# A change to a kernel

A Trainium2 kernel in raw Bass. Each change is traced through the code before it is run; then its result is given, and at the end why.

## The inputs

From the reference program:

~~~python
kernel_name = 'mk_lm_tower_d2_tok_ids1024_r4_85170c'
~~~

The reference program's inputs, by name, type and shape:

~~~text
x: int32 [8, 1024]
L0_tok_embed_table: float32 [64, 256]
L0_tok_conv_w: float32 [256, 256, 4]
L0_tok_conv_b: float32 [256]
L0_tok_norm_w: float32 [256]
L0_attn_conv_w: float32 [512, 256, 3]
L0_attn_conv_b: float32 [512]
L0_attn_in_w: float32 [512, 512]
L0_attn_in_b: float32 [512]
L0_attn_A_log: float32 [512, 16]
L0_attn_Dskip: float32 [512]
L0_attn_dt_w: float32 [512, 512]
L0_attn_dt_b: float32 [512]
L0_attn_Bp_w: float32 [16, 512]
L0_attn_Bp_b: float32 [16]
L0_attn_Cp_w: float32 [16, 512]
L0_attn_Cp_b: float32 [16]
L0_attn_out_w: float32 [256, 512]
L0_attn_out_b: float32 [256]
L0_ffn_gate_W: float32 [256, 4]
L0_ffn_gate_b: float32 [4]
L0_ffn_W1: float32 [4, 256, 256]
L0_ffn_b1: float32 [4, 256]
L0_ffn_g1: float32 [4, 256]
L0_ffn_be1: float32 [4, 256]
L0_ffn_W2: float32 [4, 256, 256]
L0_ffn_b2: float32 [4, 256]
L0_ffn_g2: float32 [4, 256]
L0_ffn_be2: float32 [4, 256]
L1_attn_W_qkv: float32 [256, 768]
L1_attn_W_o: float32 [256, 256]
L1_ffn_tile_sigs: float32 [8, 32]
L1_ffn_W: float32 [8, 256, 256]
L1_ffn_b: float32 [8, 256]
~~~

## The kernel

This version passes the check below. Parts that the changes do not touch are left out, as marked.

~~~python
from contextlib import ExitStack
import numpy as np
import concourse.bass as bass
from concourse import mybir
ALU = mybir.AluOpType
ACT = mybir.ActivationFunctionType
F32 = mybir.dt.float32
BF16 = mybir.dt.bfloat16
I32 = mybir.dt.int32
AX_X = mybir.AxisListType.X
P = 128
B = 8
S = 1024
D = 256
NT = S // P
DC = D // P
HALF = 512
NH = S // HALF
VOCAB = 64
TAPS = 4
E = 512
EC = E // P
NS = 16
K3 = 3
NE = 4
HEADS = 16
DH = 16
QUADS = HEADS // 4
TILES = 8
# ... lines 30 to 35 left out
        self.sem, self.per_batch, self.start = sem, per_batch, start
    def at(self, b, n):
        return b * self.per_batch + (n + self.start)
class Chain:
    def __init__(self, eng, signal, base):
        self.eng, self.sem, self.base, self.n = eng, signal.sem, base, 0
    def step(self, ins):
        self.n += 1
        ins.then_inc(self.sem, 1)
# ... lines 45 to 48 left out
PROB_GROUPS = [(i, max(half * HALF, i * P), (half + 1) * HALF - max(half * HALF, i * P), i * P >= half * HALF)
               for half in range(NH) for i in range(NT) if i * P < (half + 1) * HALF]
def by_heads(groups, banks):
    units = []
    for group in groups:
        size = banks * (2 if group[2] <= HALF // 2 else 1)
        units += [(*group, tuple(range(j, j + size))) for j in range(0, 4, size)]
    return units
MAX_UNITS = by_heads(MAX_GROUPS, 1)
PROB_UNITS = by_heads(PROB_GROUPS, 2)
# ... lines 59 to 67 stand in the diff
Q_PARTS = (0, 0, 1, 1, 0, 2)
K_PARTS = (0, 1, 0, 1, 2, 0)
STACK = DH * len(Q_PARTS)
SHIFT = 3
BIAS_ROWS = 96
TILES_IN_SCAN = EC * NS
RING = 4
LEAD = 2
POOL_STATES = ()
SCAN_TILES = [(k // NS, k % NS) for k in range(TILES_IN_SCAN)]
BY_POOL = [n in POOL_STATES for c, n in SCAN_TILES]
def made_before(k, by_pool):
    return sum(made == by_pool for made in BY_POOL[:k])
# ... lines 81 to 88 stand in the diff
    return 0 if k < SINGLE else k % 2
def turn_plan(g):
    plan = []
    for n in range(UNITS + LAG):
# ... lines 93 to 113 left out
def build(nc, a, out):
    with ExitStack() as ctx:
        def sb(name, shape, dt=F32):
            return ctx.enter_context(nc.sbuf_tensor(name, shape, dt))
        def signal(name, per_batch=0, start=0):
            return Signal(ctx.enter_context(nc.semaphore(name)), per_batch, start)
        ident = sb("ident", [P, P])
# ... lines 121 to 124 left out
        ones_bf = sb("ones_bf", [BIAS_ROWS, P], BF16)
# ... lines 126 to 135 left out
        dt_b = sb("dt_b", [P, EC])
        bc_w = sb("bc_w", [P, EC, 2 * NS])
        bc_b = sb("bc_b", [2 * NS, 1])
# ... lines 139 to 144 stand in the diff
        bias = sb("bias", [BIAS_ROWS, 2 * NE + 1, D], BF16)
        g1 = sb("g1", [P, NE, DC])
        be1 = sb("be1", [P, NE, DC])
        g2 = sb("g2", [P, NE, D])
        be2 = sb("be2", [NE, D])
        w_o = sb("w_o", [P, DC, D])
        route = sb("route", [P, NT, TILES])
# ... lines 152 to 180 left out
        buf_decay = sb("buf_decay", [P, EC * S])
        buf_scan = sb("buf_scan", [P, 4 * S])
# ... lines 183 to 211 left out
        delta = buf_delta[:, :].rearrange("p (c s) -> p c s", c=EC)
        du = buf_du[:, :].rearrange("p (c s) -> p c s", c=EC)
        y = buf_y[:, :].rearrange("p (c s) -> p c s", c=EC)
        scan = buf_scan[:, :].rearrange("p (c s) -> p c s", c=RING)
# ... lines 216 to 226 left out
        gate_T = buf_du[0:NE, 12 * D:12 * D + S]
        half_w = 2 * S
        stack = [[part.bitcast(BF16).rearrange("p (j s) -> p j s", j=4)
                  for part in (buf[:, 0:half_w], buf[:, half_w:])] for buf in (buf_u, buf_y, buf_delta)]
        w_qk = buf_y[:, 0:half_w].rearrange("p (c n m) -> p c n m", c=DC, n=8)
        head_rot = buf_scan[:, 0:2 * S].rearrange("p (r s) -> p r s", r=2)
        plain = buf_decay[:, 0:half_w].rearrange("p (r s) -> p r s", r=2)
# ... lines 234 to 240 stand in the diff
        y_tok = xn
        c_dram = nc.dram_tensor("c_rows_dram", (NS, S), F32, kind="Internal").ap()
        qk_dram = nc.dram_tensor("qk_parts", (4, SHIFT, P, S), BF16, kind="Internal").ap()
        ps = ctx.enter_context(nc.psum_tensor("ps", [P, 8, HALF], F32))
        def heads_view(bank, cols, heads):
            if len(heads) == 2:
# ... lines 247 to 251 left out
        def probs_view(slot, cols, heads):
            if len(heads) == 2:
                return probs[:, slot, :, 0:cols]
            return probs[:, slot, :, :].rearrange("p r (h s) -> p (r h) s", h=2)[:, :, 0:cols]
        b_bank = ps[:, 0:2, :].rearrange("p r s -> p (r s)")
        decay = [ps[:, 2 + 2 * r:4 + 2 * r, :].rearrange("p r s -> p (r s)") for r in range(2)]
        y_bank = ps[:, 6:8, :].rearrange("p r s -> p (r s)")
        def tile_bank(i):
            return ps[:, i // 2, (i % 2) * D:(i % 2 + 1) * D]
# ... lines 261 to 286 left out
        u_ready = signal("u_ready", EC * NH)
        dt_mm = signal("dt_mm", EC * NH)
# ... lines 289 to 300 stand in the diff
        b_copied = signal("b_copied", POOL_DRIVES)
        c_saved = signal("c_saved", 16)
        c_in = [signal(f"c_in{r}", 16 * TILES_IN_SCAN // RING) for r in range(RING)]
        decay_ready = signal("decay_ready", TILES_IN_SCAN)
        drive_made = signal("drive_made", DVE_DRIVES)
        drive_pooled = signal("drive_pooled", POOL_DRIVES, start=2)
# ... lines 307 to 313 stand in the diff
        gate_exp = signal("gate_exp", 1)
        gate_ready = signal("gate_ready", 1)
# ... lines 316 to 353 left out
        pv_done = signal("pv_done", UNITS * QUADS)
# ... lines 355 to 358 left out
        route_mm = signal("route_mm", TILES, start=1)
        routed = signal("routed", TILES, start=2)
        h_final = signal("h_final", 1)
        stored = signal("stored", 16, start=1)
# ... lines 363 to 369 stand in the diff
            (ident_bf, a["c_ident_bf"].bitcast(BF16)), (mask_rows, a["c_mask_rows"].bitcast(BF16)), (mask_cols, a["c_mask_cols"].bitcast(BF16)),
            (conv_in_w, a["mix_conv_w"]), (in_w, a["in_w"]), (tok_w, a["tok_conv_w"]), (emb_T, a["emb_T"]),
# ... lines 372 to 375 left out
        def wait_b_used(eng, b, k):
            if BY_POOL[k]:
                eng.wait_ge(b_copied.sem, b_copied.at(b, made_before(k + 1, True)))
            else:
                eng.wait_ge(drive_made.sem, drive_made.at(b, made_before(k + 1, False)))
        def alone(eng):
            eng.sem_inc(passed.sem, 1)
# ... lines 383 to 385 left out
        def _(sp):
# ... lines 387 to 390 left out
            def place_quad(b, g):
                for r, which in enumerate((Q_PARTS, K_PARTS)):
                    for m, t in enumerate(which):
                        src = qk_dram[2 * (g // 2) + r, t].rearrange("(q j d) s -> q d j s", q=2, j=4)[g % 2]
                        sp.dma_start(stack[g % STACKS][r][DH * m:DH * (m + 1), :, :], src).then_inc(placed[g].sem, 16)
            def place_rows(b, g):
                sp.wait_ge(side_read.sem, side_read.at(b, SIDE["rows", g, 0] + 1))
# ... lines 398 to 400 left out
            def load_ids(b):
                for j in range(TAPS):
                    late = TAPS - 1 - j
                    half = slice((j % 2) * VOCAB, (j % 2 + 1) * VOCAB)
# ... lines 405 to 409 left out
            with sp.Fori(0, B) as b:
# ... lines 411 to 416 left out
                sp.dma_start(c_dram, bc_full[NS:2 * NS, :]).then_inc(c_saved.sem, 16)
                sp.wait_ge(c_saved.sem, c_saved.at(b, 16))
                alone(sp)
                for k, (c, n) in enumerate(SCAN_TILES):
                    sp.wait_ge(read_out.sem, read_out.at(b, k + 1 - RING))
                    alone(sp)
                    sp.dma_start(c_rows[:, k % RING, :], c_dram[n].partition_broadcast(P))\
                      .then_inc(c_in[k % RING].sem, 16)
                sp.wait_ge(mix_mm.sem, mix_mm.at(b, NT // 2))
# ... lines 426 to 448 left out
                sp.wait_ge(score_mm.sem, score_mm.at(b, UNITS))
# ... lines 450 to 452 left out
                sp.wait_ge(score_mm.sem, score_mm.at(b, 3 * UNITS))
# ... lines 454 to 460 left out
        def _(pool):
# ... lines 462 to 467 left out
            pool.memset(ones_bf[:, :], 1.0).then_inc(preset.sem, 1)
            pool.memset(bias[:, :, :], 0.0).then_inc(preset.sem, 1)
# ... lines 470 to 474 left out
            with pool.Fori(0, B) as b:
                def pool_drive(k):
                    at = made_before(k, True)
                    pool.wait_ge(b_copied.sem, b_copied.at(b, at + 1))
                    pool.wait_ge(scan_ready.sem, scan_ready.at(b, k + 1 - RING))
                    nc.gpsimd.tensor_tensor(drive[k % RING], du[:, SCAN_TILES[k][0], :], b_rows[:, at % 2, :],
                                            ALU.mult).then_inc(drive_pooled.sem, 1)
                def finish_delta(c, part):
                    if part == 0:
                        pool.wait_ge(sp_ln.sem, sp_ln.at(b, c + 1))
                        nc.gpsimd.tensor_tensor(delta[:, c, :], delta[:, c, :], du[:, c, :],
                                                ALU.add).then_inc(delta_ready.sem, 1)
                    else:
                        pool.wait_ge(delta_ready.sem, delta_ready.at(b, c + 1))
                        nc.gpsimd.tensor_tensor(du[:, c, :], delta[:, c, :], u[:, c, :],
                                                ALU.mult).then_inc(du_rest.sem, 1)
                for k, (c, n) in enumerate(SCAN_TILES):
# ... lines 492 to 495 left out
                    pool.wait_ge(c_in[k % RING].sem, c_in[k % RING].at(b, 16 * (k // RING + 1)))
                    pool.wait_ge(scan_ready.sem, scan_ready.at(b, k + 1))
                    nc.gpsimd.tensor_tensor(scan[:, k % RING, :], scan[:, k % RING, :], c_rows[:, k % RING, :],
                                            ALU.mult).then_inc(read_out.sem, 1)
                pool.wait_ge(mix_mm.sem, mix_mm.at(b, NT // 2))
# ... lines 501 to 505 left out
                for s in range(STEPS):
                    e, p = s // (NT // 2), s % (NT // 2)
                    tiles = slice(2 * p, 2 * p + 2)
                    pool.wait_ge(out_norm.sem, out_norm.at(b, s + 1))
                    nc.gpsimd.tensor_tensor(z2[:, s % 2, :, :], z2[:, s % 2, :, :],
                                            g2[:, e, :].unsqueeze(1).to_broadcast([P, 2, D]),
                                            ALU.mult).then_inc(out_scaled.sem, 1)
# ... lines 513 to 517 left out
                    nc.gpsimd.tensor_tensor(h[:, tiles, :], h[:, tiles, :], z2[:, s % 2, :, :],
                                            ALU.add).then_inc(out_added.sem, 1)
# ... lines 520 to 522 left out
                pool.memset(v_ext[:, :, :], 1.0).then_inc(att_set.sem, 1)
# ... lines 524 to 539 left out
        def _(act):
            act.wait_ge(weights_in.sem, ALL_IN)
            nc.scalar.activation(neg_a[:, :, :], a_log, ACT.Exp).then_inc(prep_act.sem, 1)
            nc.scalar.activation(sign_T, sigs_T, ACT.Sign).then_inc(prep_act.sem, 1)
            for n in range(K3 * DC):
                act.wait_ge(prep_mm.sem, n + 1)
                nc.scalar.activation(conv_in[:, n // DC, n % DC, :], ps[:, n % 4, :],
                                     ACT.Copy).then_inc(prep_act.sem, 1)
            def copy_turned(b, k, p):
                act.wait_ge(ln_turned.sem, ln_turned.at(b, k * 4 + p + 1))
                nc.scalar.activation(xT[:, :, 1 + 2 * P * p:1 + 2 * P * (p + 1)],
                                     ps[:, 6 + p % 2, :].rearrange("p (c s) -> p c s", c=DC),
                                     ACT.Copy).then_inc(xT_ready.sem, 1)
            def root(dst, src, scale, eps, done):
                nc.scalar.activation(dst, src, ACT.Sqrt, bias=eps[:, 0:1], scale=scale).then_inc(done.sem, 1)
            def norm_root(b, norm, p):
                tiles = slice(2 * p, 2 * p + 2)
# ... lines 557 to 566 left out
            with act.Fori(0, B) as b:
                for i in range(NT):
# ... lines 569 to 571 left out
                    if i % 2:
                        act.wait_ge(tok_sq.sem, tok_sq.at(b, i + 1))
                        alone(act)
                        root(tok_rms[:, i - 1:i + 1], square_sum[:, i - 1:i + 1], 1.0 / D, rms_eps, tok_root)
                norm_and_turn(b, 0, 0)
                for n, (c, half) in enumerate(U_ORDER):
# ... lines 578 to 595 stand in the diff
                        nc.scalar.activation(du[:, c, :], delta[:, c, :], ACT.Relu).then_inc(dt_relu.sem, 1)
                    elif part == 1:
                        act.wait_ge(dt_relu.sem, dt_relu.at(b, NH + c))
                        nc.scalar.activation(delta[:, c, :], delta[:, c, :], ACT.Abs).then_inc(dt_abs.sem, 1)
                    elif part == 2:
                        act.wait_ge(dt_abs.sem, dt_abs.at(b, NH + c))
# ... lines 602 to 608 stand in the diff
                    for half in range(NH):
# ... lines 610 to 616 stand in the diff
                def decay_of(k):
                    c, n = SCAN_TILES[k]
                    if n == 0:
# ... lines 620 to 626 stand in the diff
                    nc.scalar.activation(decay[decay_slot(k)], delta[:, c, :], ACT.Exp,
                                         scale=neg_a[:, n, c:c + 1]).then_inc(decay_ready.sem, 1)
                def copy_b(k):
                    at = made_before(k, True)
                    act.wait_ge(b_rows_mm.sem, b_rows_mm.at(b, k + 1))
                    act.wait_ge(drive_pooled.sem, drive_pooled.at(b, at - 1))
                    nc.scalar.activation(b_rows[:, at % 2, :], b_bank, ACT.Copy).then_inc(b_copied.sem, 1)
# ... lines 634 to 648 stand in the diff
                        act.wait_ge(hid_stats.sem, hid_stats.at(b, k + 1))
                        root(exp_dev[:, 0, k % 2, :], exp_mv[:, 0, k % 2, :, 1], 1.0, ln_eps, hid_dev)
                    if k >= 2:
# ... lines 652 to 665 left out
                    if k == 1:
                        act.wait_ge(gate_shift.sem, gate_shift.at(b, 1))
                        nc.scalar.activation(gate[:, :, :], gate[:, :, :], ACT.Exp).then_inc(gate_exp.sem, 1)
                    if k == 2:
                        act.wait_ge(gate_turned.sem, gate_turned.at(b, 1))
                        nc.scalar.activation(gate_T, ps[0:NE, 4:6, :].rearrange("p r s -> p (r s)"),
                                             ACT.Copy).then_inc(gate_T_ready.sem, 1)
# ... lines 673 to 685 left out
                for g in range(QUADS):
                    for k, (i, t0, cols, diag, heads) in enumerate(PROB_UNITS):
                        n = g * UNITS + k
                        act.wait_ge(score_mm.sem, score_mm.at(b, n + 1))
                        if n >= PROBS:
                            act.wait_ge(pv_done.sem, pv_done.at(b, n + 1 - PROBS))
                        nc.scalar.activation(probs_view(n % PROBS, cols, heads),
                                             heads_view(2 + 2 * (n % SLOTS), cols, heads),
                                             ACT.Exp, scale=float(DH) ** -0.5).then_inc(prob_ready.sem, 1)
                        if k + 1 in (HALF_UNITS + 2, UNITS):
                            done = int(k + 1 == UNITS)
                            act.wait_ge(pv_done.sem, pv_done.at(b, g * UNITS + (UNITS if done else HALF_UNITS)))
                            if g > 0:
                                act.wait_ge(side_mm.sem, side_mm.at(b, SIDE["y", g - 1, done] + 1))
                            nc.scalar.activation(y_sum[:, done, :], ps[:, 6 + done, :],
                                                 ACT.Copy).then_inc(y_copied.sem, 1)
# ... lines 702 to 705 left out
        def _(pe):
            mm = nc.tensor.matmul
# ... lines 708 to 732 left out
            pe.wait_ge(prep_dve.sem, PREP_ROUTE)
# ... lines 734 to 738 left out
            pe.wait_ge(prep_dve.sem, PREP_ROUTE + 1)
# ... lines 740 to 754 left out
            with pe.Fori(0, B) as b:
# ... lines 756 to 771 left out
                for n, (f, half) in enumerate(U_ORDER):
                    if n == 2:
                        pe.wait_ge(xT_ready.sem, xT_ready.at(b, 4))
                    if n == 1:
                        turn(b, 0, 0, pairs=(3,))
                    if n >= 4:
                        pe.wait_ge(u_ready.sem, u_ready.at(b, n - 3))
                    for m in range(K3 * DC):
                        k, c = m // DC, m % DC
                        last = mm(ps[:, n % 4, :], conv_in[:, k, c, f * P:(f + 1) * P],
# ... lines 782 to 798 stand in the diff
                    for half in range(NH):
# ... lines 800 to 815 stand in the diff
                pe.wait_ge(bc_split.sem, bc_split.at(b, 1))
                alone(pe)
# ... lines 818 to 857 stand in the diff
                    if k < STEPS:
                        e, p = k // (NT // 2), k % (NT // 2)
# ... lines 860 to 945 left out
                def side_unit(kind, g, k):
# ... lines 947 to 952 left out
                    if kind == "raw":
                        i, s0, cols, diag, heads = MAX_UNITS[k]
# ... lines 955 to 979 left out
                for g in range(QUADS):
                    q, key = stack[g % STACKS]
                    for n in range(UNITS + LAG):
                        if n < UNITS:
                            i, t0, cols, diag, heads = PROB_UNITS[n]
# ... lines 985 to 988 left out
                            if g * UNITS + n >= SLOTS:
                                pe.wait_ge(prob_ready.sem, prob_ready.at(b, g * UNITS + n + 1 - SLOTS))
                            view = heads_view(2 + 2 * ((g * UNITS + n) % SLOTS), cols, heads)
                            for jj, j in enumerate(heads):
                                last = mm(view[:, jj, :], key[0:STACK + SHIFT, j, i * P:(i + 1) * P],
                                          q[0:STACK + SHIFT, j, t0:t0 + cols], start=True, stop=not diag)
                                if diag:
# ... lines 996 to 1015 stand in the diff
                    side_unit(*unit)
                pe.wait_ge(side_read.sem, side_read.at(b, len(SIDE)))
# ... lines 1018 to 1037 left out
        def _(dve):
            tt, ts = nc.vector.tensor_tensor, nc.vector.tensor_scalar
            own = Chain(dve, prep_dve, 0)
# ... lines 1041 to 1046 stand in the diff
            own.step(nc.vector.tensor_reduce(best, pos_scores, AX_X, ALU.max))
            own.step(nc.vector.memset(taken, 0.0))
            own.settle()
            own.step(tt(is_best, pos_scores, best.unsqueeze(2).to_broadcast([P, NT, TILES]), ALU.is_ge))
            own.settle()
            for t in range(TILES):
# ... lines 1053 to 1088 left out
            def layer_norm_phase(b, k, prepare, p):
# ... lines 1090 to 1098 left out
                if p > 0:
# ... lines 1100 to 1103 left out
                    for i in (2 * p - 2, 2 * p - 1):
                        ts(xn[:, i, :], h[:, i, :], mv[:, i, 0:1], rstd[:, i:i + 1], ALU.subtract,
                           ALU.mult).then_inc(ln_norm.sem, 1)
# ... lines 1107 to 1116 left out
            with dve.Fori(0, B) as b:
                dve.wait_ge(trig_in.sem, trig_in.at(b, 16))
                for i in range(NT):
                    dve.wait_ge(tok_mm.sem, tok_mm.at(b, i + 1))
                    tt(rotated[:, i % 2, :], ps[:, i % 2, :], trig[:, i, :], ALU.mult).then_inc(tok_rot.sem, 1)
                    dve.wait_ge(tok_rot.sem, tok_rot.at(b, i + 1))
                    tt(xn[:, i, :], rotated[:, i % 2, 0:D], rotated[:, i % 2, D:2 * D],
                       ALU.add).then_inc(tok_sum.sem, 1)
                dve.wait_ge(stored.sem, stored.at(b, 0))
                alone(dve)
                def scale_tokens(p):
                    tiles = slice(2 * p, 2 * p + 2)
                    dve.wait_ge(tok_root.sem, tok_root.at(b, p + 1))
                    nc.vector.reciprocal(tok_scale[:, tiles], tok_rms[:, tiles]).then_inc(tok_rec.sem, 1)
# ... lines 1131 to 1140 left out
                tt(bc_rest, bc_full, bc_parts[0:2 * NS, :], ALU.subtract)
                dve.drain()
                nc.vector.tensor_copy(bc_part[:, 0:S], bc_rest)
                dve.drain()
                nc.vector.tensor_copy(bc_parts[2 * NS:4 * NS, :], bc_part[:, 0:S])
# ... lines 1146 to 1158 stand in the diff
                    if n == 0 and c > 0:
                        dve.wait_ge(du_rest.sem, du_rest.at(b, c))
                        alone(dve)
# ... lines 1162 to 1178 stand in the diff
                        dve.wait_ge(drive_pooled.sem, drive_pooled.at(b, made_before(k + 1, True)))
                    else:
# ... lines 1181 to 1187 stand in the diff
                        tt(all_h[:, p * HALF:(p + 1) * HALF], all_h[:, p * HALF:(p + 1) * HALF], ps[:, p, :], ALU.add)
                    return add
                layer_norm(b, 1, add_product(mix_mm))
# ... lines 1191 to 1205 left out
                def expert_stage(k):
# ... lines 1207 to 1218 left out
                    if s >= 0:
# ... lines 1220 to 1222 left out
                        tt(exp_rstd[:, 1, s % 2, :], exp_rstd[:, 1, s % 2, :],
                           gate[:, 2 * (s % 4):2 * (s % 4) + 2, s // (NT // 2)], ALU.mult).then_inc(out_gated.sem, 1)
# ... lines 1225 to 1263 left out
                for k in range(2, STEPS + 2):
                    expert_stage(k)
                    if 3 <= k < 3 + NT // 2:
                        p = k - 3
                        dve.wait_ge(be_mm.sem, be_mm.at(b, p + 1))
                        tt(all_h[:, p * HALF:(p + 1) * HALF], all_h[:, p * HALF:(p + 1) * HALF], ps[:, 4 + p % 2, :],
                           ALU.add).then_inc(be_added.sem, 1)
# ... lines 1271 to 1274 left out
                for n in range(4):
# ... lines 1276 to 1280 left out
                    for r, dst in enumerate((plain, swapped)):
                        bank = 4 * (n in (1, 2)) + 2 * r
                        tt(dst[:, n % 2, :], ps[:, bank:bank + 2, :].rearrange("p r s -> p (r s)"),
                           head_rot[:, r, :], ALU.mult).then_inc(qk_turned.sem, 1)
                    dve.wait_ge(qk_turned.sem, qk_turned.at(b, 2 * n + 2))
                    tt(plain[:, n % 2, :], plain[:, n % 2, :], swapped[:, n % 2, :],
                       ALU.add).then_inc(qk_sum.sem, 1)
# ... lines 1288 to 1297 left out
                def side_unit(kind, g, k):
# ... lines 1299 to 1301 left out
                    if kind == "raw":
                        i, s0, cols, diag, heads = MAX_UNITS[k]
# ... lines 1304 to 1311 left out
                    else:
                        y4 = ps[:, bank, :].rearrange("p (i j d) -> p i j d", i=NT // NH, j=4)
                        nc.vector.reciprocal(den_rec[:, k, :, :], y4[:, :, :, DH]).then_inc(den_ready.sem, 1)
                        dve.wait_ge(den_ready.sem, den_ready.at(b, NH * g + k + 1))
                        tiles = slice(k * (NT // NH), (k + 1) * (NT // NH))
                        tt(y_tok[:, tiles, 4 * DH * g:4 * DH * (g + 1)].rearrange("p i (j d) -> p i j d", j=4),
                           y4[:, :, :, 0:DH], den_rec[:, k, :, :].unsqueeze(3).to_broadcast([P, NT // NH, 4, DH]),
                           ALU.mult).then_inc(side_read.sem, 1)
# ... lines 1320 to 1347 left out
                with dve.Fori(0, TILES // 2) as m:
                    for k in range(2):
                        dve.wait_ge(route_mm.sem, route_mm.at(b, k + 1) + m * 2)
                        for i in range(NT):
                            last = nc.vector.scalar_tensor_tensor(
                                h[:, i, :], ps[:, 4 * k + i // 2, (i % 2) * D:(i % 2 + 1) * D],
                                route[:, i, bass.ds(m * 2 + k, 1)], h[:, i, :], ALU.mult, ALU.add)
                        last.then_inc(routed.sem, 1)
# ... lines 1356 to 1362 stand in the diff
    def bf16_bits(x):
        return (np.ascontiguousarray(x, f32).view(np.uint32) >> 16).astype(np.uint16)
    c = {}
    c["c_ident"] = np.eye(P, dtype=f32)
    c["c_ident_bf"] = bf16_bits(np.eye(P))
    later = np.triu(np.ones((P, P), bool), 1)
# ... lines 1369 to 1375 left out
    both = np.concatenate([np.cos(emb), np.sin(emb) * sign], axis=1).astype(f32)
    c["c_trig"] = both.reshape(NT, P, 2 * D).transpose(1, 0, 2).copy()
    half = DH // 2
# ... lines 1379 to 1381 left out
    rows = np.stack([np.concatenate([cos, cos]), np.concatenate([-sin, sin])], axis=1)
# ... lines 1383 to 1394 left out
def layouts(i):
    def chunks(w):
# ... lines 1397 to 1400 left out
    both = np.concatenate([np.arange(D), swap])
# ... lines 1402 to 1410 left out
    r["in_w"] = chunks(i["L0_attn_in_w"].T)
    r["in_b"] = column(i["L0_attn_in_b"])
    r["dt_w"] = chunks(i["L0_attn_dt_w"].T)
    r["dt_b"] = column(i["L0_attn_dt_b"])
    r["bc_w"] = chunks(np.concatenate([i["L0_attn_Bp_w"], i["L0_attn_Cp_w"]]).T)
    r["bc_b"] = np.concatenate([i["L0_attn_Bp_b"], i["L0_attn_Cp_b"]])[:, None]
# ... lines 1417 to 1422 stand in the diff
    r["g1"] = i["L0_ffn_g1"].reshape(NE, DC, P).transpose(2, 0, 1)
    r["be1"] = i["L0_ffn_be1"].reshape(NE, DC, P).transpose(2, 0, 1)
    r["g2"], r["be2"] = i["L0_ffn_g2"], i["L0_ffn_be2"]
    w = np.stack([i["L0_ffn_W1"], i["L0_ffn_W2"]]).reshape(2, NE, DC, P, D)
    r["w_moe"] = w.transpose(3, 0, 1, 2, 4).reshape(P, -1)
    r["w_route"] = i["L1_ffn_W"].transpose(0, 2, 1).reshape(TILES, DC, P, D).transpose(2, 0, 1, 3).reshape(P, -1)
# ... lines 1429 to 1432 left out
    cols = np.concatenate([r0 * D + order[c * P:(c + 1) * P]
# ... lines 1434 to 1450 left out
~~~

## The check

Each version is built for the chip and then run in the instruction-level simulator with its race detector on. The run must end, and the outputs must be finite and agree with the reference within bounds. A version can fail by a data race, a semaphore race, a deadlock, NaN or inf, wrong values, a read of memory that it has not written, or a refusal by the build. The simulator fills memory that was never written with NaN and refuses most reads of bytes that still belong to an earlier tile. The race detector takes semaphore waits and drains, with what follows from them, as order. Queue order serves between TensorE's matmuls and transposes, except in the row-tile case below; on another engine it does not order a compute instruction's write after an earlier compute instruction's read, whatever the distance. It also counts as data races, when nothing orders them, two engines on one PSUM bank and 32-partition quadrant, reads included; two matmuls from different row tiles of one tiling mode into one bank and quadrant; and two Pool instructions in which different Q7 cores both read or both write the same 16 partitions, the cores being counted from each operand's start partition. A wait on an engine's compute instruction covers its earlier compute instructions. Most reads of SBUF or PSUM bytes last written under another tensor's name are refused, padding included.

## Change 1, to the kernel above

~~~diff
--- before.py
+++ after.py
@@ -59,9 +59,10 @@
 RAW = len(MAX_UNITS)
 UNITS = len(PROB_UNITS)
 HALF_UNITS = sum(t0 < HALF for i, t0, cols, diag, heads in PROB_UNITS)
+FULL = [heads[-1] == 3 for i, t0, cols, diag, heads in PROB_UNITS]
 SLOTS = 2
 LAG = SLOTS
-PROBS = 3
+PROBS = 4
 EARLY = 8
 STACKS = 3
 U_ORDER = [(0, 0), (1, 0), (0, 1), (1, 1)] + [(c, half) for c in range(2, EC) for half in range(NH)]
@@ -81,8 +82,8 @@
 DVE_DRIVES = made_before(TILES_IN_SCAN, False)
 POOL_DRIVES = made_before(TILES_IN_SCAN, True)
 STEPS = NE * NT // 2
-DT_BANKS = (2, 6, 4, 6)
-SINGLE = 3
+DT_BANKS = (2, 6, 4, 4)
+SINGLE = 12
 SOFTEN = (5, 6, 7, 8)
 FINISH = (10, 12)
 def decay_slot(k):
@@ -139,6 +140,8 @@
         neg_a = sb("neg_a", [P, NS, EC])
         d_skip = sb("d_skip", [P, EC])
         out_w = sb("out_w", [P, EC, D])
+        out_w_turned = sb("out_w_turned", [P, EC, D])
+        skip_diag = sb("skip_diag", [P, EC, P // 2])
         pick_state = sb("pick_state", [3 * 2 * NS, 2 * NS, P], BF16)
         gate_w = sb("gate_w", [P, DC, NE])
         gate_b = sb("gate_b", [1, NE])
@@ -234,7 +237,7 @@
         swapped = buf_decay[:, half_w:].rearrange("p (r s) -> p r s", r=2)
         parts = buf_delta[:, 0:2 * SHIFT * S // 2].bitcast(BF16).rearrange("p (r t s) -> p r t s", r=2, t=SHIFT)
         probs = buf_decay[:, 0:PROBS * S].rearrange("p (r j s) -> p r j s", r=PROBS, j=2)
-        y_sum = buf_decay[:, PROBS * S:].rearrange("p (r s) -> p r s", r=NH)
+        y_sum = buf_scan[:, 2 * S:3 * S].rearrange("p (r s) -> p r s", r=NH)
         v_cols = HEADS * (DH + 1) + 16
         v_ext = buf_du[:, 0:NT * v_cols].rearrange("p (i n) -> p i n", i=NT)
         max_rows = buf_du[0:4 * SHIFT, NT * v_cols:NT * v_cols + S].bitcast(BF16).rearrange("p (r s) -> p r s", r=2)
@@ -289,12 +292,11 @@
         dt_pre = signal("dt_pre", EC * NH - NH)
         dt_abs = signal("dt_abs", NH + EC - 1)
         dt_relu = signal("dt_relu", NH + EC - 1)
-        sp_exp = signal("sp_exp", EC)
+        sp_exp = signal("sp_exp", NH + EC - 1)
         sp_ln = signal("sp_ln", EC)
         delta_ready = signal("delta_ready", EC)
         du_ready = signal("du_ready", 1)
         du_rest = signal("du_rest", EC - 1)
-        y_init = signal("y_init", EC)
         bc_mm = signal("bc_mm", 1)
         bc_split = signal("bc_split", 1)
         b_rows_mm = signal("b_rows_mm", TILES_IN_SCAN)
@@ -307,7 +309,7 @@
         scan_ready = signal("scan_ready", TILES_IN_SCAN, start=RING)
         read_out = signal("read_out", TILES_IN_SCAN, start=RING)
         y_added = signal("y_added", TILES_IN_SCAN, start=RING)
-        y_out = signal("y_out", EC)
+        y_out = signal("y_out", EC - 1 + NH)
         mix_mm = signal("mix_mm", NT // 2)
         gate_mm = signal("gate_mm", 1)
         gate_shift = signal("gate_shift", 1)
@@ -363,7 +365,7 @@
         loads = [
              (ident, a["c_ident"]), (norm_w[:, :], a["tok_norm_w"].partition_broadcast(P)), (vocab_col, a["c_vocab"]),
             (in_b, a["in_b"]), (conv_b, a["mix_conv_b"]), (dt_w, a["dt_w"]), (dt_b, a["dt_b"]), (bc_w, a["bc_w"]),
-            (bc_b, a["bc_b"]), (d_skip, a["d_skip"]), (out_w, a["out_w"]),
+            (bc_b, a["bc_b"]), (d_skip, a["d_skip"]), (out_w, a["out_w"]), (out_w_turned, a["out_w_turned"]),
             (gate_w, a["gate_w"]), (gate_b, a["gate_b"]), (bias_f, a["bias"].partition_broadcast(BIAS_ROWS)), (g1, a["g1"]),
             (be1, a["be1"]), (g2, a["g2"].partition_broadcast(P)), (be2, a["be2"]),
             (w_o, a["w_o"]), (pick_state, a["c_pick_state"].bitcast(BF16)),
@@ -578,18 +580,14 @@
                     act.wait_ge(u_mm.sem, u_mm.at(b, n + 1))
                     nc.scalar.activation(u[:, c, half * HALF:(half + 1) * HALF], ps[:, n % 4, :], ACT.Silu,
                                          bias=u_bias[:, c:c + 1]).then_inc(u_ready.sem, 1)
-                    if half:
-                        act.wait_ge(u_ready.sem, u_ready.at(b, n + 1))
-                        alone(act)
-                        nc.scalar.activation(y[:, c, :], u[:, c, :], ACT.Identity,
-                                             scale=d_skip[:, c:c + 1]).then_inc(y_init.sem, 1)
                 for half in range(NH):
                     cols = slice(half * HALF, (half + 1) * HALF)
                     act.wait_ge(dt_mm.sem, dt_mm.at(b, half + 1))
                     nc.scalar.activation(delta[:, 0, cols], ps[:, DT_BANKS[0] + half, :], ACT.Abs,
                                          bias=dt_b[:, 0:1]).then_inc(dt_abs.sem, 1)
-                    nc.scalar.activation(du[:, 0, cols], ps[:, DT_BANKS[0] + half, :], ACT.Relu,
-                                         bias=dt_b[:, 0:1]).then_inc(dt_relu.sem, 1)
+                    act.wait_ge(dt_abs.sem, dt_abs.at(b, half + 1))
+                    nc.scalar.activation(delta[:, 0, cols], delta[:, 0, cols], ACT.Exp,
+                                         scale=-1.0).then_inc(sp_exp.sem, 1)
                 def soften(c, part):
                     if part == 0:
                         act.wait_ge(dt_pre.sem, dt_pre.at(b, NH * c))
@@ -602,7 +600,7 @@
                         nc.scalar.activation(delta[:, c, :], delta[:, c, :], ACT.Exp,
                                              scale=-1.0).then_inc(sp_exp.sem, 1)
                     else:
-                        act.wait_ge(sp_exp.sem, sp_exp.at(b, c + 1))
+                        act.wait_ge(sp_exp.sem, sp_exp.at(b, NH + c))
                         nc.scalar.activation(delta[:, c, :], delta[:, c, :], ACT.Ln,
                                              bias=1.0).then_inc(sp_ln.sem, 1)
                 def keep_step(c):
@@ -610,7 +608,6 @@
                         act.wait_ge(dt_mm.sem, dt_mm.at(b, NH * c + half + 1))
                         nc.scalar.activation(delta[:, c, half * HALF:(half + 1) * HALF], ps[:, DT_BANKS[c] + half, :],
                                              ACT.Identity, bias=dt_b[:, c:c + 1]).then_inc(dt_pre.sem, 1)
-                soften(0, 2)
                 soften(0, 3)
                 act.wait_ge(dt_relu.sem, dt_relu.at(b, NH))
                 alone(act)
@@ -620,7 +617,7 @@
                         act.wait_ge(delta_ready.sem, delta_ready.at(b, c + 1))
                         alone(act)
                     if k == SINGLE:
-                        act.wait_ge(dt_pre.sem, dt_pre.at(b, NH * 2))
+                        act.wait_ge(dt_pre.sem, dt_pre.at(b, NH * 3))
                         alone(act)
                     if k > 0:
                         act.wait_ge(scan_ready.sem, scan_ready.at(b, k if k < SINGLE else k - 1))
@@ -634,15 +631,24 @@
                 decay_of(0)
                 keep_step(1)
                 decay_of(1)
+                def complete_y(c):
+                    act.wait_ge(y_added.sem, y_added.at(b, NS * (c + 1)))
+                    nc.scalar.activation(y[:, c, :], y_bank, ACT.Copy).then_inc(y_out.sem, 1)
                 for k, (c, n) in enumerate(SCAN_TILES):
+                    if k == SINGLE // 2 - 1:
+                        keep_step(2)
                     if k + LEAD == SINGLE:
-                        keep_step(2)
-                    if k + LEAD == SINGLE + 1:
                         keep_step(3)
                     if k + LEAD < TILES_IN_SCAN:
                         decay_of(k + LEAD)
+                    if c > 0 and n == 0:
+                        complete_y(c - 1)
                     if c + 1 < EC and n in SOFTEN:
                         soften(c + 1, SOFTEN.index(n))
+                act.wait_ge(y_added.sem, y_added.at(b, TILES_IN_SCAN))
+                for half in range(NH):
+                    nc.scalar.activation(y[:, EC - 1, half * HALF:(half + 1) * HALF], ps[:, 6 + half, :],
+                                         ACT.Copy).then_inc(y_out.sem, 1)
                 norm_and_turn(b, 1, 1)
                 for k in range(STEPS + 2):
                     if k < STEPS:
@@ -782,17 +788,18 @@
                                   xT[:, c, half * HALF + k:half * HALF + k + HALF],
                                   start=(m == 0), stop=(m == K3 * DC - 1))
                     last.then_inc(u_mm.sem, 1)
-                pe.wait_ge(u_ready.sem, u_ready.at(b, EC * NH))
                 for half in range(NH):
+                    pe.wait_ge(u_ready.sem, u_ready.at(b, EC * NH - 1 + half))
                     for e in range(EC):
                         last = mm(ps[0:2 * NS, 4 + half, :], bc_w[:, e, :],
                                   u[:, e, half * HALF:(half + 1) * HALF], start=(e == 0), stop=(e == EC - 1))
                 last.then_inc(bc_mm.sem, 1)
-                def project_step(f, half):
-                    for e in range(EC):
+                def project_step(f, half, chunks=range(EC)):
+                    for e in chunks:
                         last = mm(ps[:, DT_BANKS[f] + half, :], dt_w[:, e, f * P:(f + 1) * P],
                                   u[:, e, half * HALF:(half + 1) * HALF], start=(e == 0), stop=(e == EC - 1))
-                    last.then_inc(dt_mm.sem, 1)
+                    if e == EC - 1:
+                        last.then_inc(dt_mm.sem, 1)
                 def state_rows(k):
                     if k > 0:
                         wait_b_used(pe, b, k - 1)
@@ -800,16 +807,35 @@
                         last = mm(ps[:, half, :], pick_state[:, SCAN_TILES[k][1], :],
                                   bc_parts[:, half * HALF:(half + 1) * HALF], start=True, stop=True)
                     last.then_inc(b_rows_mm.sem, 1)
+                def add_quarters(weights, values, start, stop):
+                    for half in range(NH):
+                        for r in range(2):
+                            rows = slice(64 * r, 64 * r + 64)
+                            at = 64 * ((r + half) % 2)
+                            last = mm(ps[at:at + 64, 6 + half, :], weights(rows),
+                                      values[rows, half * HALF:(half + 1) * HALF], start=start, stop=stop)
+                    return last
                 def add_share(k):
                     c, n = SCAN_TILES[k]
                     if n == 0 and c > 0:
                         pe.wait_ge(y_out.sem, y_out.at(b, c))
+                    if n == 0:
+                        alone(pe)
+                        add_quarters(lambda rows: skip_diag[rows, c, :], u[:, c, :], True, False)
                     pe.wait_ge(read_out.sem, read_out.at(b, k + 1))
                     alone(pe)
-                    for half in range(NH):
-                        last = mm(ps[:, 6 + half, :], ident[:, :], scan[:, k % RING, half * HALF:(half + 1) * HALF],
-                                  start=(n == 0), stop=(n == NS - 1))
-                    last.then_inc(y_added.sem, 1)
+                    add_quarters(lambda rows: ident[rows, rows], scan[:, k % RING, :], False, n == NS - 1).then_inc(y_added.sem, 1)
+                def mix_bias(pairs):
+                    for p in pairs:
+                        mm(ps[:, p, :], ones_bf[:, :],
+                           bias[:, 2 * NE, :].unsqueeze(1).to_broadcast([BIAS_ROWS, 2, D]), start=True, stop=False)
+                def mix(e, tiles):
+                    for i in tiles:
+                        last = mm(tile_bank(i), y[:, e, i * P:(i + 1) * P],
+                                  (out_w if i < NT // NH else out_w_turned)[:, e, :], start=False,
+                                  stop=(e == EC - 1 and i % 2 == 1))
+                        if e == EC - 1 and i % 2:
+                            last.then_inc(mix_mm.sem, 1)
                 project_step(0, 0)
                 project_step(0, 1)
                 project_step(1, 0)
@@ -818,40 +844,37 @@
                 state_rows(0)
                 project_step(1, 1)
                 state_rows(1)
-                project_step(2, 0)
                 state_rows(2)
-                project_step(2, 1)
+                pe.wait_ge(dt_pre.sem, dt_pre.at(b, NH))
+                alone(pe)
                 for k in range(TILES_IN_SCAN):
                     if k + LEAD + 1 < TILES_IN_SCAN:
                         state_rows(k + LEAD + 1)
-                    if k == 0:
-                        pe.wait_ge(dt_pre.sem, dt_pre.at(b, NH))
-                        alone(pe)
-                        project_step(3, 0)
-                        project_step(3, 1)
-                    if k == 1:
-                        pe.wait_ge(dt_pre.sem, dt_pre.at(b, EC * NH - NH))
-                        alone(pe)
                     if k > 0:
                         add_share(k - 1)
-                wait_b_used(pe, b, TILES_IN_SCAN - 1)
-                pe.wait_ge(scan_ready.sem, scan_ready.at(b, TILES_IN_SCAN - 1))
-                alone(pe)
-                for p in range(NT // 2):
-                    mm(ps[:, p, :], ones_bf[:, :], bias[:, 2 * NE, :].unsqueeze(1).to_broadcast([BIAS_ROWS, 2, D]),
-                       start=True, stop=False)
-                for e in range(EC):
-                    if e == 1:
-                        add_share(TILES_IN_SCAN - 1)
-                    if e < 3:
-                        pe.wait_ge(y_out.sem, y_out.at(b, 3))
-                    else:
-                        pe.wait_ge(y_out.sem, y_out.at(b, 4))
-                    for i in range(NT):
-                        last = mm(tile_bank(i), y[:, e, i * P:(i + 1) * P], out_w[:, e, :], start=False,
-                                  stop=(e == EC - 1 and i % 2 == 1))
-                        if e == EC - 1 and i % 2:
-                            last.then_inc(mix_mm.sem, 1)
+                    for c, first in ((2, 1), (3, SINGLE // 2)):
+                        if first <= k < first + 4:
+                            part = k - first
+                            if part == 0 and c == 3:
+                                pe.wait_ge(dt_pre.sem, dt_pre.at(b, NH * 2))
+                                alone(pe)
+                            project_step(c, part // 2, range(2 * (part % 2), 2 * (part % 2) + 2))
+                    if k == TILES_IN_SCAN - 2:
+                        wait_b_used(pe, b, TILES_IN_SCAN - 1)
+                        pe.wait_ge(y_out.sem, y_out.at(b, EC - 1))
+                        alone(pe)
+                        mix_bias(range(2))
+                        for e in range(EC - 1):
+                            mix(e, range(NT // 2))
+                        pe.wait_ge(scan_ready.sem, scan_ready.at(b, TILES_IN_SCAN - 1))
+                        alone(pe)
+                        mix_bias(range(2, 4))
+                        for e in range(EC - 1):
+                            mix(e, range(NT // 2, NT))
+                add_share(TILES_IN_SCAN - 1)
+                for half in range(NH):
+                    pe.wait_ge(y_out.sem, y_out.at(b, EC + half))
+                    mix(EC - 1, range(half * NT // NH, (half + 1) * NT // NH))
                 turn(b, 1, 1)
                 pe.wait_ge(moe_w_in.sem, moe_w_in.at(b, 16))
                 for k in range(STEPS + 2):
@@ -996,20 +1019,22 @@
                                     last = mm(view[:, jj, 0:P], ident_bf[:, :], mask_cols[:, :],
                                               start=False, stop=True)
                             last.then_inc(score_mm.sem, 1)
-                        if n >= LAG:
+                        if n >= LAG and FULL[n - LAG]:
                             i, t0, cols, diag, heads = PROB_UNITS[n - LAG]
                             half = t0 // HALF
                             at = g * UNITS + n - LAG
                             pe.wait_ge(prob_ready.sem, prob_ready.at(b, at + 1))
                             if i == 0 and g > 0:
                                 pe.wait_ge(y_copied.sem, y_copied.at(b, NH * (g - 1) + half + 1))
-                            weights = probs_view(at % PROBS, cols, heads)
-                            for jj, j in enumerate(heads):
-                                v0 = (DH + 1) * (4 * g + j)
-                                last = mm(ps[32 * j:32 * j + 32, 6 + half, t0 - half * HALF:HALF],
-                                          v_ext[:, i, v0:v0 + 32], weights[:, jj, :],
-                                          start=(i == 0), stop=(i == (half + 1) * (NT // NH) - 1))
-                            last.then_inc(pv_done.sem, 1)
+                            for unit in range(at + 1 - 4 // len(heads), at + 1):
+                                heads = PROB_UNITS[unit - g * UNITS][4]
+                                weights = probs_view(unit % PROBS, cols, heads)
+                                for jj, j in enumerate(heads):
+                                    v0 = (DH + 1) * (4 * g + j)
+                                    last = mm(ps[32 * j:32 * j + 32, 6 + half, t0 - half * HALF:HALF],
+                                              v_ext[:, i, v0:v0 + 32], weights[:, jj, :],
+                                              start=(i == 0), stop=(i == (half + 1) * (NT // NH) - 1))
+                                last.then_inc(pv_done.sem, 1)
                         for unit in PLANS[g][n]:
                             side_unit(*unit)
                 for unit in LAST:
@@ -1041,6 +1066,9 @@
             dve.wait_ge(weights_in.sem, ALL_IN)
             dve.wait_ge(preset.sem, 8)
             dve.wait_ge(prep_act.sem, 1)
+            for c in range(EC):
+                for rows in (slice(0, P // 2), slice(P // 2, P)):
+                    own.step(ts(skip_diag[rows, c, :], ident[rows, rows], d_skip[rows, c:c + 1], None, ALU.mult))
             own.step(ts(neg_a[:, :, :], neg_a[:, :, :], -1.0, None, ALU.mult))
             dve.wait_ge(prep_mm.sem, K3 * DC + 3)
             pos_scores = ps[:, 7, 0:NT * TILES].rearrange("p (i t) -> p i t", t=TILES)
@@ -1146,13 +1174,16 @@
                 tt(bc_rest, bc_rest, bc_part[:, 0:S], ALU.subtract)
                 dve.drain()
                 nc.vector.tensor_copy(bc_parts[4 * NS:6 * NS, :], bc_rest).then_inc(bc_split.sem, 1)
+                for half in range(NH):
+                    dve.wait_ge(dt_abs.sem, dt_abs.at(b, half + 1))
+                    ts(du[:, 0, half * HALF:(half + 1) * HALF], ps[:, DT_BANKS[0] + half, :], dt_b[:, 0:1], 0.0,
+                       ALU.add, ALU.max).then_inc(dt_relu.sem, 1)
+                dve.wait_ge(dt_relu.sem, dt_relu.at(b, NH))
                 dve.wait_ge(sp_ln.sem, sp_ln.at(b, 1))
-                dve.wait_ge(dt_relu.sem, dt_relu.at(b, NH))
                 tt(delta[:, 0, :], delta[:, 0, :], du[:, 0, :], ALU.add).then_inc(delta_ready.sem, 1)
                 dve.wait_ge(delta_ready.sem, delta_ready.at(b, 1))
                 tt(du[:, 0, :], delta[:, 0, :], u[:, 0, :], ALU.mult).then_inc(du_ready.sem, 1)
                 dve.wait_ge(du_ready.sem, du_ready.at(b, 1))
-                dve.wait_ge(y_init.sem, y_init.at(b, EC))
                 alone(dve)
                 def make_drive(k):
                     c, n = SCAN_TILES[k]
@@ -1162,17 +1193,13 @@
                     dve.wait_ge(b_rows_mm.sem, b_rows_mm.at(b, k + 1))
                     dve.wait_ge(scan_ready.sem, scan_ready.at(b, k + 1 - RING))
                     tt(drive[k % RING], du[:, SCAN_TILES[k][0], :], b_bank, ALU.mult).then_inc(drive_made.sem, 1)
-                def complete_y(c):
-                    dve.wait_ge(y_added.sem, y_added.at(b, NS * (c + 1)))
-                    tt(y[:, c, :], y[:, c, :], y_bank, ALU.add).then_inc(y_out.sem, 1)
-                for k in range(LEAD):
-                    if not BY_POOL[k]:
-                        make_drive(k)
+                make_drive(0)
                 for k, (c, n) in enumerate(SCAN_TILES):
-                    if k + LEAD < TILES_IN_SCAN and not BY_POOL[k + LEAD]:
+                    if k == 1:
+                        make_drive(1)
+                        make_drive(2)
+                    if k > 0 and k + LEAD < TILES_IN_SCAN:
                         make_drive(k + LEAD)
-                    if c > 0 and n == 1:
-                        complete_y(c - 1)
                     dve.wait_ge(y_added.sem, y_added.at(b, k + 1 - RING))
                     dve.wait_ge(decay_ready.sem, decay_ready.at(b, k + 1))
                     if BY_POOL[k]:
@@ -1181,7 +1208,6 @@
                         dve.wait_ge(drive_made.sem, drive_made.at(b, made_before(k + 1, False)))
                     nc.vector.tensor_tensor_scan(scan[:, k % RING, :], decay[decay_slot(k)], drive[k % RING], 0.0, ALU.mult,
                                                  ALU.add).then_inc(scan_ready.sem, 1)
-                complete_y(EC - 1)
                 def add_product(made):
                     def add(p):
                         dve.wait_ge(made.sem, made.at(b, p + 1))
@@ -1356,7 +1382,7 @@
                         dve.wait_ge(routed.sem, routed.at(b, k + 1) + m * 2)
                 dve.drain().then_inc(h_final.sem, 1)
 PREP_MM = K3 * DC + 5
-PREP_ROUTE = 4 + 2 * TILES
+PREP_ROUTE = 4 + 2 * EC + 2 * TILES
 PREP_DVE = PREP_ROUTE + 19
 def constants():
     f32 = np.float32
@@ -1417,6 +1443,7 @@
     r["a_log"] = i["L0_attn_A_log"].reshape(EC, P, NS).transpose(1, 2, 0)
     r["d_skip"] = column(i["L0_attn_Dskip"])
     r["out_w"] = chunks(i["L0_attn_out_w"].T)
+    r["out_w_turned"] = np.concatenate([r["out_w"][P // 2:], r["out_w"][:P // 2]])
     r["gate_w"] = chunks(i["L0_ffn_gate_W"])
     r["gate_b"] = i["L0_ffn_gate_b"][None]
     r["bias"] = np.concatenate([i["L0_ffn_b1"], i["L0_ffn_b2"], i["L0_attn_out_b"][None]])
~~~

### Trace

1. The hunks in order.
- Constants: `FULL` added, `PROBS` 3→4, `DT_BANKS` becomes (2,6,4,4), `SINGLE` 3→12.
- New SBUF: `out_w_turned`, `skip_diag`; `y_sum` moves into `buf_scan`.
- Signals: `sp_exp` per batch 5, `y_init` removed, `y_out` per batch 5; one more load.
- ACT: y initialisation removed, Abs then Exp for chunk 0, `keep_step` moved, `complete_y` moved here, SINGLE wait becomes `NH * 3`.
- PE: `bc` waits per half, `project_step` in chunks, `add_quarters` on banks 6 and 7, mix rearranged, PV matmuls grouped by `FULL`.
- DVE: prep of `skip_diag`, Relu of chunk 0, drive order, `complete_y` removed.
- Host: `PREP_ROUTE` + 2·EC, `out_w_turned`.

2. `skip_diag`: written by `own.step(ts(skip_diag[rows, c, :], ident[rows, rows], d_skip[rows, c:c + 1], None, ALU.mult))`, 4·2 = 8 steps, which equals 2·EC in `PREP_ROUTE`. All operands start on the same quadrant (0 or 64). PE waits `prep_dve` at `PREP_ROUTE` before its loop, so the first read follows the writes.

3. `add_quarters` geometry. Half 0: r=0 goes to partitions 0–63 of bank 6, r=1 to 64–127. Half 1: r=0 goes to 64–127 of bank 7, r=1 to 0–63. Do two row tiles meet in one bank and quadrant? Within a bank each row tile has its own two quadrants, the same ones on every call, so no. `start=True` of the skip matmul clears only the quadrants written, as the Trainium skill's PSUM page states for trn2, so it does not clear its neighbour's bits. The channel halves come out swapped for tokens 512–1023; `out_w_turned` swaps the weight rows, and `mix` uses it for i ≥ 4. The values agree.

4. `bc` waits. `U_ORDER` ends (3,0),(3,1). At count 7 every half 0 is ready; half 1 waits for 8. The reads are covered.

5. Chunk 0 softening. ACT does Abs from bank 2+half, `dt_abs`, then Exp; `sp_exp` reaches 2, and `soften(0, 3)` waits NH + 0 = 2. DVE waits `dt_abs` half+1 before reading the same bank, so ACT's read of that bank has finished. `decay_of(0)` into banks 2 and 3 follows ACT's `dt_relu` wait for NH. For c = 1..3 `sp_exp` stands at NH + c after its part 2, which matches its wait.

6. Projections. c=1 uses banks 6 and 7; PE waits `dt_pre` 2 before the scan loop, so y_bank is free. c=2 uses banks 4 and 5 at trips k=1..4, after `bc_split`. Trip 1 runs chunks 0,1 of half 0, trip 2 chunks 2,3, and `if e == EC - 1` increments once per half. c=3 runs at k=6..9 after `dt_pre` 4, which `keep_step(2)` supplies at ACT trip 5. `keep_step(3)` at ACT trip 10 reads them. Do decays touch banks 4 and 5 in that time? Slot 0 (banks 2, 3) holds for k < 12, and `decay_of(13)` is the first in slot 1, after `dt_pre` 6 in ACT's waits. This is ordered.

7. Does the loop start deadlock? DVE makes drive 0, runs scan 0, then drives 1, 2, 3 and scan 1. PE's `state_rows(2)` needs drive 1, which needs scan 0, which needs decay 0 and drive 0; `decay_of(0)` needs only DVE's chunk 0 work. Drive 2 needs `state_rows(2)`, which needs drive 1. Each step has its supplier. A middle trip: PE trip k issues `state_rows(k+3)` after drive k+2, made before scan k. No cycle appears.

8. Decay slots around SINGLE. The slot is `return 0 if k < SINGLE else k % 2`; the wait is `act.wait_ge(scan_ready.sem, scan_ready.at(b, k if k < SINGLE else k - 1))`. With the old SINGLE = 3: decay 2 in slot 0, decay 3 in slot 1, waiting for 2 scans, whose slot had no scan reader yet; decay 4 in slot 0 waits for 3 scans, which includes scan 2. With SINGLE = 12: decay 11 goes to slot 0 and waits for 11 scans (0..10). Decay 12 goes to 12 % 2 = slot 0 too and waits for 12 − 1 = 11 scans, again 0..10. Scan 11, which reads decay 11 from banks 2 and 3, is not in that count.

9. Does some other wait on ACT cover scan 11 before decay 12? ACT trip 9 issues `decay_of(11)`. Trip 9 has n = 9, not in `SOFTEN` (5..8). Trip 10 issues `keep_step(3)`, which waits `dt_mm` 7 and 8. Those come from PE trips 7 and 9; trip 9 also waits `read_out` for share 8 and `wait_b_used` for drive 11. DVE makes drive 11 at its trip 9, before scan 9. None of it requires scan 11. `dt_pre` 6 is ACT's own. n = 12 is not 0, so no `delta_ready` wait. Pool and SP stand in none of these chains beyond that.

10. Can DVE be ahead by another route? Scan 11 waits `decay_ready` 12, that is decay 11 finished. ACT then does two short copies of 512 columns and starts decay 12 into the same banks. Scan 11 runs 1024 columns. ACT's write and DVE's read of banks 2 and 3 are unordered, and the write may replace decay 11 before it is read. The Trainium skill's PSUM page also has ACT write against DVE read in one bank and quadrant as a collision. Later pairs are sound: decay 13 in slot 1, decay 14 in slot 0 after 13 scans.

11. Remaining places. ACT's `complete_y(c)` waits `y_added` 16(c+1), and PE waits `y_out` c before the next `start=True`, so banks 6 and 7 hand over. In the mix, banks 0 and 1 are taken after the last drive, banks 2 and 3 after 63 scans; decay 62 in slot 0 is scan index 62, so it is covered. The last scan reads slot 1, banks 4 and 5, free of mixing.

12. Attention. A narrow group has one unit, a wide group two; a deferred unit's PV comes one trip later. ACT unit n needs PV of n − 4, issued by PE at trip n − 1 at the latest, while score n + 1 waits only for probability n. No cycle. `probs` fills 4·S = EC·S exactly, and `y_sum` lies past `head_rot`.

13. The fault of steps 8 to 10 lies on every batch's path at tile 12, needs no special schedule to be unordered, and nothing earlier fails. The forecast is a data race on the decay banks 2 and 3, between the Exp of tile 12 and scan 11; wrong values would be a consequence.

Verdict before the run: it fails with a data race (chance of passing: 4 in 100).

### Result

The version failed with a data race.

~~~text
PsumBankConflict: PSUM bank conflict (core 0): Activation WRITE(ps) and the earlier DVE READ(ps) both use PSUM bank 2, partitions 0-31, and nothing orders them: the earlier instruction is DVE instruction #142 and engine Activation is only synchronized with DVE instructions through #140.
Prior Instruction I-6255 : DVE TensorScalarPtr wait:S[drive_made]>=R[DVE_tmp_6229] out=[dt.float32@buf_scan_set+3072:[[4096, 128], [1, 1024]]] in=[dt.float32@ps_set+1024:[[4096, 128], [1, 1024]], 0, dt.float32@xT_set+1027:[[2052, 128], [1, 1024]]] op0=AluOpType.mult reverse0=False op1=AluOpType.add reverse1=False apply_transpose=False is_tensor_scalar_addr=False is_scalar_tensor_tensor=True is_tensor_tensor_scan=True negate_second_output=False  update:S[scan_ready]++1
Current Instruction I-1381 : ACT Activation wait:S[scan_ready]>=R[Activation_tmp_1368] out=[dt.float32@ps_set+1024:[[4096, 128], [1, 1024]]] in=[dt.float32@buf_delta_set:[[4096, 128], [1, 1024]], 0, dt.float32@neg_a_set+48:[[64, 128], [1, 1]], 0] func=ActivationFunctionType.Exp  update:S[decay_ready]++1
~~~

## Trying a fix

Step 8 found it. `neg_a_set+48` marks decay 12, `buf_scan_set+3072` marks scan 11, DVE #142; Activation is ordered only through #140, scan 10. Bank 2 is slot 0. The tile at `SINGLE` must wait for `k` scans; this keeps `SINGLE = 12`.

~~~diff
--- before.py
+++ after.py
@@ -621,5 +621,5 @@
                         alone(act)
                     if k > 0:
-                        act.wait_ge(scan_ready.sem, scan_ready.at(b, k if k < SINGLE else k - 1))
+                        act.wait_ge(scan_ready.sem, scan_ready.at(b, k if k <= SINGLE else k - 1))
                     nc.scalar.activation(decay[decay_slot(k)], delta[:, c, :], ACT.Exp,
                                          scale=neg_a[:, n, c:c + 1]).then_inc(decay_ready.sem, 1)
~~~

Decay 12 now waits for 12 scans, so scan 11 has read banks 2 and 3. Decay 13 opens slot 1 and decay 14 still waits for 13 scans, which include scan 12. Scan 11 needs only decay 11, drive 11 and eight finished shares, all supplied without decay 12, so no deadlock appears. The remaining risk is a second fault in the quartered matmuls, the moved `y_sum` or left-out lines. Chance of passing: 86 in 100.

The patched version passed the check.

The run confirms that counting scan 11 before decay 12 removes the conflict; the version was not run on a chip. It cures the fault and gives up only the overlap of that Exp with scan 11; By reading, `SINGLE = 13` would also mend it. The forecast's "Scan 11 needs only" is false: `make_drive(13)` comes first on DVE, waiting for `b_rows_mm` 14, but it needs no decay 12.

## Why change 1 failed

A wait for k − 1 scans before decay k suits only slots that alternate. Before the change, `SINGLE = 3` put decays 2, 3 and 4 in slots 0, 1 and 0, so parity protected the switch. The rule of bank and quadrant is in the check and on the Trainium skill's PSUM page. On a chip, where the two overlap, the Exp can also replace values that scan 11 has not read (not run).

The trace in hindsight. Steps 8 to 10 decided it, and they hold.

Step 12 is false in "score n + 1 waits only for probability n". `prob_ready.at(b, g * UNITS + n + 1 - SLOTS)` makes the score of unit n + 1 wait for count n, whose last probability is unit n − 1. The "only" also could not be tested, as lines beside that wait are left out. Its finding of no cycle is not disturbed, since the true wait is weaker.

The pass of the patched version settles, for the simulator, the doubts over the quadrant matmuls, the loop start and the attention order.

To carry over. When a switch point moves between single and alternating buffering, check its parity: compute slot and awaited count for the last tile before it and the first two after it, since a k − 1 wait is short if the last tile before the switch and the first one after it share a slot.
